# A change to a kernel

A Trainium2 kernel in raw Bass. Each change is traced through the code before it is run; then its result is given, and at the end why.

## The inputs

From the reference program:

~~~python
kernel_name = 'mk_adj_preln_d4_adj_r2_f394b6'
~~~

The reference program's inputs, by name, type and shape:

~~~text
x: float32 [32, 256, 128]
adj: int32 [32, 256, 256]
L0_gnn_W_msg: float32 [128, 128]
L0_gnn_W_upd: float32 [128, 128]
L0_gnn_bias: float32 [128]
L1_gnn_W: float32 [128, 128]
L1_gnn_b: float32 [128]
L1_gnn_a: float32 [64, 1]
L2_gnn_W1: float32 [64, 128]
L2_gnn_b1: float32 [64]
L2_gnn_g1: float32 [64]
L2_gnn_be1: float32 [64]
L2_gnn_W2: float32 [1, 64]
L2_gnn_b2: float32 [1]
L2_gnn_Wg: float32 [128, 128]
L2_gnn_bg: float32 [128]
L2_gnn_gg: float32 [128]
L2_gnn_beg: float32 [128]
L2_gnn_Wt: float32 [128, 256]
L2_gnn_bt: float32 [128]
~~~

## The kernel

This version passes the check below. Parts that the changes do not touch are left out, as marked.

~~~python
from contextlib import ExitStack
import concourse.bass as bass
from concourse import mybir
F32 = mybir.dt.float32
BF16 = mybir.dt.bfloat16
I32 = mybir.dt.int32
ALU = mybir.AluOpType
ACT = mybir.ActivationFunctionType
AX_X = mybir.AxisListType.X
P = 128
B = 32
N = 256
F = 128
T = N // P
HEADS = 4
HD = F // HEADS
MID = 64
HALF = N // 2
GROUPS = 4
ROWS = P // GROUPS
STEPS = ROWS // 2
CHUNK = GROUPS * T * HALF
WRAP = N + HALF
RING = 4
PAIR_BANKS = 4
NEG = -9.0e15
EPS = 1e-5
SCORE_SCALE = float(F) ** -0.5
KEPT = STEPS // 2
MADE = STEPS - KEPT
KEPT_SLOTS = 2
SQ_LAG = 3
KEEP_LAG = 3
LINEAR_LAG = 4
PAIRS = float(B * N * N)
BOUNCE_AT = 2
S_OUT_AT, EXP_AT, YG_OUT_AT = 1, 10, 6
FULL_AT, TR_AT, YT_AT, YG_AT = 6, 12, 14, 4
MASK_AT, NORM_AT, TRC_AT, YTC_AT, BY_AT = 11, 14, 1, 5, 10
def wait(eng, sem, count):
    if not isinstance(count, int) or count > 0:
        eng.wait_ge(sem, count)
def sweep(eng, depth, body):
    first = depth + 2 + depth % 2
    for n in range(first):
        body(n, n % 2)
    with eng.Fori(first // 2, B // 2) as pair:
        body(pair * 2, 0)
        body(pair * 2 + 1, 1)
    for n in range(B, B + depth):
        body(n, n % 2)
def is_kept(k):
    return k % 2 == 0
def has(b):
    return not isinstance(b, int) or 0 <= b < B
def build(nc, x, adj, w_msg, w_upd, bias0, w_l1, b_l1, a_l1, w1, b1, g1, be1, w2, b2, wg, bg, gg, beg, wt, bt, out):
    skew = nc.dram_tensor("skew", (T, P, N), F32, kind="Internal")
    kept = nc.dram_tensor("kept", (B * KEPT, P, CHUNK), F32, kind="Internal")
    with ExitStack() as ctx:
        def sb(name, shape, dt=F32):
            return ctx.enter_context(nc.sbuf_tensor(name, shape, dt))
        def sem(name):
            return ctx.enter_context(nc.semaphore(name))
        XR = sb("XR", [P, B * N])
        MN = sb("MN", [P, B * T * N], BF16)
        HT3 = sb("HT3", [P, B * WRAP])
        YG = sb("YG", [P, B * N])
        H = sb("H", [P, 2, T, F])
        HT = sb("HT", [P, 2, N])
        D = sb("D", [P, RING, 2, CHUNK])
        L = sb("L", [P, 2, CHUNK])
        K = sb("K", [P, KEPT_SLOTS, CHUNK])
        AJ = D[:, 0, 0, :].bitcast(I32).rearrange("p (s n) -> p s n", s=2)
        A01 = D[:, 0, 1, :].rearrange("p (s n) -> p s n", s=2)
        ZM = D[:, 1, 0, 0:2 * T * (F + 1)].rearrange("p (s t f) -> p s t f", s=2, t=T)
        ZU = D[:, 1, 1, 0:2 * T * F].rearrange("p (s n) -> p s n", s=2)
        PR = D[:, 0:2, :, :]
        PTA = D[:, 2:4, :, :]
        V = L[:, 0, 0:2 * T * HEADS * (HD + 1)].rearrange("p (s t h d) -> p s t h d", s=2, t=T, h=HEADS)
        TMP = L[:, 1, 0:N]
        EI = L[:, 1, N:N + 2 * T * HEADS].rearrange("p (s t h) -> p s t h", s=2, t=T)
        WJ = YG[:, 0:HEADS * P].rearrange("p (h i) -> p h i", h=HEADS)
        WV = YG[:, 1024:1024 + F + HEADS]
        BV = YG[0:1, 1280:1280 + F + HEADS]
        WM = YG[:, 2048:2048 + 2 * F].rearrange("p (h d) -> p h d", d=HD)
        W01 = YG[:, 2304:2304 + 2 * F]
        B0 = YG[:, 2560:2560 + F]
        WL1 = WV[:, 0:F]
        BL1 = YG[:, 2816:2816 + F]
        AB = YG[:, 2944:2944 + 2 * HD]
        WGN = YG[:, 3008:3008 + F]
        WTN = YG[:, 3136:3136 + 2 * F]
        SD = YG[:, 5120:5120 + B * STEPS]
        SQ = YG[:, 6144:6144 + B * STEPS]
        SM = sb("SM", [P, 1, T * N])
        PT = sb("PT", [P, 1, T * N])
        SM3 = D[:, 0, 0, :].rearrange("p (s n) -> p s n", s=2)
        OUT = D[:, 1, 0, 0:2 * N].rearrange("p (s n) -> p s n", s=2)
        PT3 = D[:, 0, 1, :].rearrange("p (s n) -> p s n", s=2)
        SS = HT[:, 0, :]
        YT = HT[:, 1, :]
        STATS = sb("STATS", [P, B * T * 8])
        ST = STATS[:, 0:B * T * 6]
        MS = STATS[:, B * T * 6:B * T * 7]
        VB = STATS[:, B * T * 7:B * T * 8]
        U = STATS[:, :].rearrange("p (t j) -> p t j", t=T)
        VA = HT[:, 0, 0:B * T]
        RSTD = sb("RSTD", [P, B * T])
        NBIAS = sb("NBIAS", [P, B * T])
        BY = sb("BY", [P, B * 6])
        MV = sb("MV", [P, 4])
        small = sb("small", [P, 64])
        mx = sb("mx", [P, 2, 8])
        rs = sb("rs", [P, 2, 8])
        ident = sb("ident", [P, P])
        eye0 = H[:, 1, 0, :]
        fold = YG[:, 7168:7168 + P]
        ones = sb("ones", [P, P])
        WA = sb("WA", [P, 2 * HEADS])
        CE = sb("CE", [P, 2 * HEADS])
        W1N = YG[0:MID, 7424:7424 + F]
        W1T = sb("W1T", [P, 2 * MID])
        PC = sb("PC", [P, 16])
        W2P = sb("W2P", [P, 2 * ROWS])
        VP = sb("VP", [P, 2 * ROWS])
        WGT = sb("WGT", [P, F])
        WTT = sb("WTT", [P, 2, F])
        BTR = sb("BTR", [1, F])
        PSUM = ctx.enter_context(nc.psum_tensor("PSUM", [P, 4096], F32))
        PW = [PSUM[:, i * 1024:(i + 1) * 1024] for i in range(PAIR_BANKS)]
        PS = [PSUM[:, i * 512:(i + 1) * 512] for i in (6, 7)]
        B1, G1, BE1, W2C, B2C = (PC[:, i:i + 1] for i in range(5))
        BG, GG, BEG = (PC[:, i:i + 1] for i in range(5, 8))
        SCALE1, SHIFT1, C0, SC0 = (PC[:, i:i + 1] for i in range(8, 12))
        SCALEY, SHIFTY = PC[:, 12:13], PC[:, 13:14]
        SLIN = PC[:, 14:15]
        def xr(b, t=None):
            return XR[:, bass.ds(b * N, N)] if t is None else XR[:, bass.ds(b * N + t * F, F)]
        def mn(b, t=None):
            return MN[:, bass.ds(b * T * N, T * N)] if t is None else MN[:, bass.ds(b * T * N + t * N, N)]
        X_LOADS = 4
        x_loaded = [sem(f"x_loaded{i}") for i in range(X_LOADS)]
        par_loaded = sem("par_loaded")
        adj_loaded = [sem(f"adj_loaded{i}") for i in range(2)]
        const_made = sem("const_made")
        prep_pe = sem("prep_pe")
        prep_v = sem("prep_v")
        vchain = sem("vchain")
        vstep = sem("vstep")
        astep = sem("astep")
        pstep = sem("pstep")
        ln_ready = sem("ln_ready")
        sd_ready = sem("sd_ready")
        sd_root = sem("sd_root")
        names = ["h", "t", "ht"]
        R = {}
        for lay in ("0", "1", "2", "3"):
            for nme in names:
                R[nme + lay] = sem(f"{nme}_ready{lay}")
        z0 = sem("z0_ready"); zm0 = sem("zm0_ready"); zu0 = sem("zu0_ready"); a01_ready = sem("a01_ready")
        agg0 = sem("agg0_ready"); deg0 = sem("deg0"); rdeg0 = sem("rdeg0"); o0 = sem("o0"); xr0 = sem("xr0"); st0 = sem("st0")
        ve1 = sem("ve1_ready"); v1 = sem("v1_ready"); ej1 = sem("ej1_ready"); ei1 = sem("ei1_ready"); zmask1 = sem("zmask1"); zl1 = sem("zl1"); mx1 = sem("mx1")
        p1 = sem("p1_ready"); pt1 = sem("pt1_ready"); ptc1 = sem("ptc1_ready"); o1 = sem("o1_ready")
        r1 = sem("r1"); n1 = sem("n1"); xr1 = sem("xr1"); st1 = sem("st1")
        ht3 = sem("ht3")
        diff_a = sem("diff_a"); abs_a = sem("abs_a"); pair_a = sem("pair_a")
        sq_a = sem("sq_a"); out_a = sem("out_a"); stored_a = [sem(f"stored_a{i}") for i in range(2)]; back_b = [sem(f"back_b{i}") for i in range(KEPT_SLOTS)]
        consts_b = sem("consts_b")
        diff_b = sem("diff_b"); abs_b = sem("abs_b"); pair_b = sem("pair_b"); relu_b = [sem("kept_relu_b"), sem("made_relu_b")]; lin_b = sem("lin_b"); direct_b = sem("direct_b"); score_b = sem("score_b")
        s_out = sem("s_out"); skewed = sem("skewed"); zeroed = sem("zeroed"); u_in = sem("u_in")
        full_b = sem("full_b"); mask_b = sem("mask_b"); max_b = sem("max_b"); exp_b = sem("exp_b"); rec_b = sem("rec_b")
        norm_b = sem("norm_b"); tr_b = sem("tr_b"); trc_b = sem("trc_b"); h_b = sem("h_b"); yt_b = sem("yt_b"); ytc_b = sem("ytc_b")
        yg_b = sem("yg_b"); ygs_b = sem("ygs_b"); by_b = sem("by_b")
        bn_y = sem("bn_y"); yl1 = sem("yl1"); yl2 = sem("yl2"); hx = sem("hx"); o2 = sem("o2"); xr2 = sem("xr2"); st2 = sem("st2")
        g3 = sem("g3"); m3 = sem("m3"); mx3 = sem("mx3"); ms3 = sem("ms3"); e3 = sem("e3"); tr3 = sem("tr3"); pt3 = sem("pt3"); hc3 = sem("hc3"); av3 = sem("av3")
        rc3 = sem("rc3"); fin3 = sem("fin3"); stored = [sem(f"stored{i}") for i in range(2)]
        block = ctx.enter_context(nc.Block())
        params = [
            (W01[:, 0:F], w_msg), (W01[:, F:2 * F], w_upd), (WL1[:, :], w_l1),
            (B0[:, :], bias0.rearrange("(a f) -> a f", a=1).broadcast_to([P, F])),
            (BL1[:, :], b_l1.rearrange("(a f) -> a f", a=1).broadcast_to([P, F])),
            (AB[:, :], a_l1.rearrange("d a -> a d").broadcast_to([P, 2 * HD])),
            (W1N[:, :], w1), (WGN[:, :], wg), (WTN[:, :], wt),
            (BTR[:, :], bt.rearrange("(a f) -> a f", a=1)),
            (B2C, b2.rearrange("(a f) -> a f", a=1).broadcast_to([P, 1])),
            (BG, bg.rearrange("(p a) -> p a", a=1)), (GG, gg.rearrange("(p a) -> p a", a=1)),
            (BEG, beg.rearrange("(p a) -> p a", a=1)),
        ]
        for half in range(2):
            rows = slice(half * MID, (half + 1) * MID)
            params += [(PC[rows, 0:1], b1.rearrange("(p a) -> p a", a=1)),
                       (PC[rows, 1:2], g1.rearrange("(p a) -> p a", a=1)),
                       (PC[rows, 2:3], be1.rearrange("(p a) -> p a", a=1)),
                       (PC[rows, 3:4], w2.rearrange("a p -> p a"))]
        @block.sync
        def _(sp):
            per = B // X_LOADS
            for i in range(X_LOADS):
                src = x[i * per:(i + 1) * per].rearrange("b (t p) f -> p (b t) f", p=P)
                dst = XR[:, i * per * N:(i + 1) * per * N].rearrange("p (g f) -> p g f", f=F)
                sp.dma_start(dst, src).then_inc(x_loaded[i], 16)
                if i == 0:
                    for dst, src in params:
                        with nc.allow_non_contiguous_dma(reason="a few parameters"):
                            sp.dma_start(dst, src).then_inc(par_loaded, 16)
            def known(value):
                return value if isinstance(value, int) else sp.snap(value)
            def load_adj(b, s):
                start, used = known(b * (N * N)), known(b - 1)
                wait(sp, a01_ready, used)
                sp.dma_start(AJ[:, s, :].rearrange("p (t j) -> p t j", t=T),
                             bass.AP(adj.tensor, start, [[N, P], [P * N, T], [1, N]])).then_inc(adj_loaded[s], 16)
            for b in range(2):
                load_adj(b, b)
            with sp.Fori(1, B // 2) as pair:
                load_adj(pair * 2, 0)
                load_adj(pair * 2 + 1, 1)
            def keep(b):
                for m in range(KEPT):
                    start, ready = known(b * (KEPT * P * CHUNK)), known(b * KEPT + m + 1)
                    sp.wait_ge(out_a, ready)
                    sp.dma_start(bass.AP(kept, start + m * P * CHUNK, [[CHUNK, P], [1, CHUNK]]),
                                 L[:, m % 2, :]).then_inc(stored_a[m % 2], 16)
            with sp.Fori(0, B) as b:
                keep(b)
            for i in range(2):
                sp.wait_ge(stored_a[i], 16 * B * KEPT // 2)
            sp.wait_ge(zeroed, 1)
            sp.dma_start(skew[:, :, :].rearrange("t p j -> p t j"), U[:, :, :]).then_inc(skewed, 16)
            sp.wait_ge(skewed, 16)
            def back(b, m):
                start, used = known(b * (KEPT * P * CHUNK)), known(b * STEPS + 2 * (m - KEPT_SLOTS) + 1)
                wait(sp, score_b, used)
                sp.dma_start(K[:, m % KEPT_SLOTS, :],
                             bass.AP(kept, start + m * P * CHUNK, [[CHUNK, P], [1, CHUNK]])).then_inc(back_b[m % KEPT_SLOTS], 16)
            def bounce(b):
                sp.wait_ge(s_out, b + 1)
                sp.dma_start(bass.AP(skew, 1, [[N + 1, P], [1, HALF]]), SS[:, 0:HALF]).then_inc(skewed, 16)
                sp.dma_start(bass.AP(skew, P * N + 1, [[N + 1, P], [1, HALF - 1]]), SS[:, HALF + 1:N]).then_inc(skewed, 16)
                sp.wait_ge(skewed, b * 32 + 48)
                sp.dma_start(U[:, :, :], skew[:, :, :].rearrange("t p j -> p t j")).then_inc(u_in, 16)
            def second_pass(b):
                for m in range(KEPT):
                    back(b, m)
                    if m == BOUNCE_AT and has(b - 1):
                        bounce(b - 1)
# ... lines 247 to 250 left out
            def store(b, s):
                start, ready = known(b * (N * F)), known(b + 1)
                sp.wait_ge(fin3, ready)
                sp.dma_start(bass.AP(out.tensor, start, [[F, P], [P * F, T], [1, F]]),
                             OUT[:, s, :].rearrange("p (t f) -> p t f", t=T)).then_inc(stored[s], 16)
# ... lines 256 to 261 left out
        def _(pool):
            pool.memset(ident[:, :], 0.0).then_inc(const_made, 1)
            pool.memset(fold[:, :], 0.0).then_inc(const_made, 1)
            pool.wait_ge(const_made, 2)
            pool.affine_select(out=ident[:, :], in_=ident[:, :], compare_op=ALU.not_equal, fill=1.0,
                               base=0, pattern=[[-1, P]], channel_multiplier=1).then_inc(const_made, 1)
            for n, off in enumerate((0, MID, -MID)):
                pool.affine_select(out=fold[:, :], in_=fold[:, :], compare_op=ALU.not_equal, fill=1.0,
                                   base=off, pattern=[[-1, P]], channel_multiplier=1).then_inc(const_made, 1)
                pool.wait_ge(const_made, 4 + n)
            pool.memset(ones[:, :], 1.0).then_inc(const_made, 1)
        @block.scalar
        def _(act):
            def root(n):
                act.wait_ge(sd_ready, n)
                act.activation(VA, VA, ACT.Sqrt).then_inc(sd_root, 1)
            def normalised(b, s, free, ready):
                wait(act, *free)
                for t in range(T):
                    ins = act.activation(H[:, s, t, :], xr(b, t), ACT.Relu,
                                         bias=NBIAS[:, bass.ds(b * T + t, 1)], scale=RSTD[:, bass.ds(b * T + t, 1)])
                ins.then_inc(ready, 1)
# ... lines 284 to 313 left out
                def transposed_out(t):
                    if has(b):
                        act.wait_ge(pt1, b * T + t + 1)
                        wait(act, o1, b - 1)
                        act.activation(PTA[:, s, t, :], PW[2][:, :], ACT.Copy).then_inc(ptc1, 1)
# ... lines 319 to 342 left out
            def layer2(n, u):
                if has(n):
                    normalised(n, u, (R["t2"], n - 1), R["h2"])
            sweep(act, 0, layer2)
            def first_pass(b):
                for k in range(STEPS):
                    n = b * STEPS + k
                    act.wait_ge(diff_a, n + 1)
                    act.activation(D[:, k % RING, :, :], D[:, k % RING, :, :], ACT.Abs,
                                   accum_out=SD[:, bass.ds(n, 1)]).then_inc(abs_a, 1)
                    if k >= SQ_LAG:
                        squares(b, k - SQ_LAG)
                    elif has(b - 1):
                        squares(b - 1, k - SQ_LAG + STEPS)
            def squares(b, k):
                n = b * STEPS + k
                if is_kept(k):
                    act.wait_ge(out_a, b * KEPT + k // 2 + 1)
                else:
                    act.wait_ge(pair_a, n + 1)
                act.activation(PW[k % PAIR_BANKS], PW[k % PAIR_BANKS], ACT.Square,
                               accum_out=SQ[:, bass.ds(n, 1)]).then_inc(sq_a, 1)
# ... lines 365 to 372 left out
            def relus(b, k):
                if is_kept(k):
                    m = k // 2
                    wait(act, lin_b, b * KEPT + m)
                    act.wait_ge(back_b[m % KEPT_SLOTS], (b * (KEPT // KEPT_SLOTS) + m // KEPT_SLOTS + 1) * 16)
                    source = K[:, m % KEPT_SLOTS, :]
                else:
                    wait(act, score_b, b * STEPS + k - 1)
                    act.wait_ge(pair_b, b * MADE + k // 2 + 1)
                    source = PW[k // 2 % 2]
                act.activation(L[:, k % 2, :], source, ACT.Relu, bias=SHIFT1, scale=SCALE1).then_inc(relu_b[k % 2], 1)
# ... lines 384 to 397 left out
            def act_tail(b, k):
                if k == YG_OUT_AT and has(b - 1):
                    act.wait_ge(yg_b, b)
                    act.activation(YG[:, bass.ds((b - 1) * N, N)], PS[1][:, N:2 * N], ACT.Identity, bias=BG).then_inc(ygs_b, 1)
                if not has(b):
                    return
                if k == S_OUT_AT:
                    act.wait_ge(score_b, (b + 1) * STEPS)
                    wait(act, skewed, b * 32 + 16 if not isinstance(b, int) or b > 0 else 0)
                    act.activation(SS[:, :], PW[2][:, 0:N], ACT.Identity, bias=C0).then_inc(s_out, 1)
                if k == 6:
# ... lines 409 to 412 left out
                    ins.then_inc(h_b, 1)
                if k == EXP_AT:
                    act.wait_ge(max_b, b + 1)
                    for t in range(T):
# ... lines 417 to 429 left out
            def project(n, u):
                if has(n):
                    wait(act, yl2, n - 1)
                    act.activation(SM3[:, u, 0:N], YG[:, bass.ds(n * N, N)], ACT.Identity, bias=SHIFTY,
                                   scale=SCALEY).then_inc(yl1, 1)
                if has(n - 1):
                    wait(act, o2, n - 2)
                    act.activation(HT[:, 1 - u, :], HT3[:, bass.ds((n - 1) * WRAP, N)], ACT.Copy).then_inc(hx, 1)
# ... lines 438 to 463 left out
        def _(pe):
# ... lines 465 to 471 left out
            def transposes(b, s, bank, h_ready, t_ready):
                pe.wait_ge(h_ready, b + 1)
                for t in range(T):
                    ins = pe.transpose(bank[:, t * P:(t + 1) * P], H[:, s, t, :], ident[:, :])
                ins.then_inc(t_ready, 1)
# ... lines 477 to 529 left out
                def transposed_probabilities(t):
                    b = n - 4
                    if has(b):
                        pe.wait_ge(p1, b * T + t + 1)
                        wait(pe, ptc1, b * T + t)
                        for jt in range(T):
                            for h in range(HEADS):
                                ins = pe.transpose(PW[2][:, (jt * HEADS + h) * P:(jt * HEADS + h + 1) * P],
                                                   PR[:, u, t, h * N + jt * P:h * N + (jt + 1) * P], ident[:, :])
                        ins.then_inc(pt1, 1)
# ... lines 540 to 548 left out
            def layer2(n, u):
                if has(n):
                    wait(pe, ht3, n - 1)
                    transposes(n, u, PS[u], R["h2"], R["t2"])
            sweep(pe, 0, layer2)
            def pair_matmuls(d, channels):
                for c in range(2):
                    for half in range(2):
                        ins = pe.matmul(channels[half * MID:(half + 1) * MID, c * 512:(c + 1) * 512], W1T[:, 0:MID],
                                        d[:, half, c * 512:(c + 1) * 512], start=True, stop=True)
                return ins
            def first_pass(b):
                for k in range(STEPS):
                    n = b * STEPS + k
                    pe.wait_ge(abs_a, n + 1)
                    wait(pe, sq_a, n - PAIR_BANKS + 1)
                    pair_matmuls(D[:, k % RING, :, :], PW[k % PAIR_BANKS]).then_inc(pair_a, 1)
# ... lines 566 to 575 left out
            def score_matmuls(b, k):
                if is_kept(k):
                    pe.wait_ge(lin_b, b * KEPT + k // 2 + 1)
                else:
                    pe.wait_ge(relu_b[1], b * MADE + k // 2 + 1)
                at = ROWS - 1 - 2 * k
                rectified = K[:, k // 2 % KEPT_SLOTS, :] if is_kept(k) else L[:, 1, :]
                for g in range(GROUPS):
                    ins = pe.matmul(PW[2][g * ROWS:(g + 1) * ROWS, 0:N], W2P[:, at:at + ROWS],
                                    rectified[:, g * N:(g + 1) * N], start=False, stop=k == STEPS - 1)
                ins.then_inc(score_b, 1)
            def linear_matmuls(k):
                at = ROWS - 1 - 2 * k
                for half in range(2):
                    for g in range(GROUPS):
                        ins = pe.matmul(PW[2][g * ROWS:(g + 1) * ROWS, 0:N], VP[:, at - half:at - half + ROWS],
                                        D[:, k // 2 % RING, half, g * N:(g + 1) * N], start=k == 1 and half == 0,
                                        stop=False)
                ins.then_inc(direct_b, 1)
# ... lines 595 to 612 left out
            def pe_tail(b, k):
                if k == YG_AT and has(b - 1):
                    pe.wait_ge(ytc_b, b)
                    pe.matmul(PS[1][:, N:2 * N], WGT[:, :], YT[:, :], start=True, stop=True).then_inc(yg_b, 1)
                if not has(b):
                    return
                if k == FULL_AT:
                    pe.wait_ge(u_in, (b + 1) * 16)
                    wait(pe, mask_b, b)
# ... lines 622 to 629 left out
                    ins.then_inc(full_b, 1)
                if k == TR_AT:
                    pe.wait_ge(norm_b, b + 1)
                    wait(pe, ygs_b, b)
# ... lines 634 to 637 left out
                    ins.then_inc(tr_b, 1)
                if k == YT_AT:
                    pe.wait_ge(trc_b, b + 1)
                    pe.wait_ge(h_b, b + 1)
# ... lines 642 to 700 left out
        def _(dve):
            done = [0]
            def chain(ins):
                done[0] += 1
                ins.then_inc(own, 1)
                dve.wait_ge(own, done[0])
            own = vchain
            def ln_stats(b):
                for t in range(T):
                    ins = dve.bn_stats(ST[:, bass.ds((b * T + t) * 6, 6)], xr(b, t))
                return ins
            def ln_finish(n_root, n_ln):
                s = ST[:, :].rearrange("p (g k) -> p g k", k=6)
                chain(dve.tensor_tensor(MS[:, :], s[:, :, 1], s[:, :, 4], ALU.add))
                chain(dve.tensor_tensor(VB[:, :], s[:, :, 1], s[:, :, 4], ALU.subtract))
                chain(dve.tensor_tensor(VA, s[:, :, 2], s[:, :, 5], ALU.add))
                chain(dve.tensor_tensor(VB[:, :], VB[:, :], VB[:, :], ALU.mult))
                chain(dve.tensor_scalar(VA, VA, 1.0 / F, EPS, ALU.mult, ALU.add))
                dve.scalar_tensor_tensor(VA, VB[:, :], 0.25, VA, ALU.mult, ALU.add).then_inc(sd_ready, 1)
                dve.wait_ge(sd_root, n_root)
                chain(dve.reciprocal(RSTD[:, :], VA))
                dve.scalar_tensor_tensor(NBIAS[:, :], MS[:, :], -0.5, RSTD[:, :], ALU.mult, ALU.mult).then_inc(ln_ready, 1)
# ... lines 723 to 819 left out
            def layer2(n, u):
                if has(n):
                    dve.wait_ge(R["t2"], n + 1)
                    dve.tensor_copy(HT3[:, bass.ds(n * WRAP, N)], PS[u][:, 0:N])
                    dve.tensor_copy(HT3[:, bass.ds(n * WRAP + N, HALF)], PS[u][:, 0:HALF]).then_inc(ht3, 1)
            sweep(dve, 0, layer2)
            dve.wait_ge(ht3, B)
            def differences(b, k, slot, halves=(0, 1)):
                for half in halves:
                    at = b * WRAP + 2 * k + half
                    ahead = bass.AP(HT3, at + 1, [[B * WRAP, P], [ROWS, GROUPS], [P - 1, T], [1, HALF]])
                    here = bass.AP(HT3, at, [[B * WRAP, P], [ROWS, GROUPS], [P, T], [0, HALF]])
                    ins = dve.tensor_tensor(D[:, slot, half, :].rearrange("p (g t d) -> p g t d", g=GROUPS, t=T),
                                            ahead, here, ALU.subtract)
                return ins
            def take_out(b, k):
                if not is_kept(k):
                    return
                m = k // 2
                dve.wait_ge(pair_a, b * STEPS + k + 1)
                wait(dve, stored_a[m % 2], (b * (KEPT // 2) + m // 2) * 16)
                dve.tensor_copy(L[:, m % 2, :], PW[k % PAIR_BANKS]).then_inc(out_a, 1)
            def first_pass(b):
                for k in range(STEPS):
                    wait(dve, pair_a, b * STEPS + k - RING + 1)
                    differences(b, k, k % RING).then_inc(diff_a, 1)
                    if k >= KEEP_LAG:
                        take_out(b, k - KEEP_LAG)
                    elif has(b - 1):
                        take_out(b - 1, k - KEEP_LAG + STEPS)
# ... lines 850 to 888 left out
            def second_pass(b):
                for k in range(STEPS):
                    if not is_kept(k):
                        m = k // 2
                        wait(dve, direct_b, b * MADE + m - RING + 1)
                        differences(b, k, m % RING, [0])
                        if k > LINEAR_LAG:
                            linear(b, k - 1 - LINEAR_LAG)
                        elif has(b - 1):
                            linear(b - 1, k - 1 - LINEAR_LAG + STEPS)
                        differences(b, k, m % RING, [1]).then_inc(diff_b, 1)
                    dve_tail(b - 1, k)
            def linear(b, k):
                dve.wait_ge(relu_b[0], b * KEPT + k // 2 + 1)
                both = K[:, k // 2 % KEPT_SLOTS, :]
                dve.scalar_tensor_tensor(both, both, SLIN, L[:, 0, :], ALU.mult, ALU.add).then_inc(lin_b, 1)
            def dve_tail(b, k):
                if k == TRC_AT and has(b - 1):
                    dve.wait_ge(tr_b, b)
                    wait(dve, yt_b, b - 1)
                    dve.tensor_copy(PT[:, 0, :], PS[1][:, :]).then_inc(trc_b, 1)
                if k == YTC_AT and has(b - 1):
                    dve.wait_ge(yt_b, b)
                    wait(dve, yg_b, b - 1)
                    dve.tensor_copy(YT[:, :], PS[1][:, 0:N]).then_inc(ytc_b, 1)
                if k == BY_AT and has(b - 1):
                    dve.wait_ge(ygs_b, b)
                    dve.bn_stats(BY[:, bass.ds((b - 1) * 6, 6)], YG[:, bass.ds((b - 1) * N, N)]).then_inc(by_b, 1)
                if not has(b):
                    return
                if k == MASK_AT:
                    dve.wait_ge(full_b, b + 1)
                    wait(dve, tr_b, b)
                    dve.tensor_tensor(SM[:, 0, :], PS[0][:, :], mn(b), ALU.add).then_inc(mask_b, 1)
                    dve.wait_ge(mask_b, b + 1)
                    dve.tensor_reduce(mx[:, 0, 0:T], SM[:, 0, :].rearrange("p (t j) -> p t j", t=T), AX_X, ALU.max,
                                      negate=True).then_inc(max_b, 1)
                if k == NORM_AT:
                    dve.wait_ge(exp_b, b + 1)
                    dve.reciprocal(rs[:, 0, 2:2 + T], rs[:, 0, 0:T]).then_inc(rec_b, 1)
# ... lines 929 to 999 left out
_INS = ['x', 'adj', 'L0_gnn_W_msg', 'L0_gnn_W_upd', 'L0_gnn_bias', 'L1_gnn_W', 'L1_gnn_b', 'L1_gnn_a',
        'L2_gnn_W1', 'L2_gnn_b1', 'L2_gnn_g1', 'L2_gnn_be1', 'L2_gnn_W2', 'L2_gnn_b2', 'L2_gnn_Wg', 'L2_gnn_bg',
        'L2_gnn_gg', 'L2_gnn_beg', 'L2_gnn_Wt', 'L2_gnn_bt']
def kernel(**inputs):
# ... lines 1004 to 1009 left out
    for name in _INS:
        a = _np.ascontiguousarray(inputs[name])
        arrays[f"in_{name}_dram"] = a
        args.append(nc.dram_tensor(f"in_{name}_dram", a.shape, _mybir.dt.from_np(a.dtype), kind="ExternalInput").ap())
    args.append(nc.dram_tensor("out_dram", (B, N, F), _mybir.dt.float32, kind="ExternalOutput").ap())
# ... lines 1015 to 1018 left out
~~~

## The check

Each version is built for the chip and then run in the instruction-level simulator with its race detector on. The run must end, and the outputs must be finite and agree with the reference within bounds. A version can fail by a data race, a semaphore race, a deadlock, NaN or inf, wrong values, a read of memory that it has not written, or a refusal by the build. The simulator fills memory that was never written with NaN and refuses most reads of bytes that still belong to an earlier tile. The race detector takes semaphore waits and drains, with what follows from them, as order. Queue order serves between TensorE's matmuls and transposes, except in the row-tile case below; on another engine it does not order a compute instruction's write after an earlier compute instruction's read, whatever the distance. It also counts as data races, when nothing orders them, two engines on one PSUM bank and 32-partition quadrant, reads included; two matmuls from different row tiles of one tiling mode into one bank and quadrant; and two Pool instructions in which different Q7 cores both read or both write the same 16 partitions, the cores being counted from each operand's start partition. A wait on an engine's compute instruction covers its earlier compute instructions. Most reads of SBUF or PSUM bytes last written under another tensor's name are refused, padding included.

## Change 1, to the kernel above

~~~diff
--- before.py
+++ after.py
@@ -34,9 +34,9 @@
 LINEAR_LAG = 4
 PAIRS = float(B * N * N)
 BOUNCE_AT = 2
-S_OUT_AT, EXP_AT, YG_OUT_AT = 1, 10, 6
-FULL_AT, TR_AT, YT_AT, YG_AT = 6, 12, 14, 4
-MASK_AT, NORM_AT, TRC_AT, YTC_AT, BY_AT = 11, 14, 1, 5, 10
+S_OUT_AT, EXP_AT, YG_OUT_AT = 1, 9, 4
+FULL_AT, TR_AT, YT_AT, YG_AT = 6, 10, 12, 2
+MASK_AT, NORM_AT, TRC_AT, YTC_AT, BY_AT = 11, 13, 15, 1, 8
 def wait(eng, sem, count):
     if not isinstance(count, int) or count > 0:
         eng.wait_ge(sem, count)
~~~

### Trace

1. The diff has one hunk of constants.
- ACT: `EXP_AT` 10→9, `YG_OUT_AT` 6→4; semaphores `max_b`, `exp_b`, `yg_b`, `ygs_b`; buffer `YG`, bank `PS[1]`.
- PE: `TR_AT` 12→10, `YT_AT` 14→12, `YG_AT` 4→2; `norm_b`, `ygs_b`, `tr_b`, `trc_b`, `h_b`, `ytc_b`, `yg_b`; bank `PS[1]` (bank 7).
- DVE: `NORM_AT` 14→13, `TRC_AT` 1→15, `YTC_AT` 5→1, `BY_AT` 10→8; `tr_b`, `yt_b`, `trc_b`, `ytc_b`, `by_b`; `PT`, `YT`, `BY`.
- No shape, address or wait count changes.

2. Are all new places reached? ROWS = 128 / 4 = 32, STEPS = 16, so k runs 0..15. `TRC_AT` = 15 is the last step and is reached; no block is skipped by its number.

3. Softmax part: ACT's k = 9 waits `max_b >= b+1`, which DVE raises at k = 11. Can DVE reach 11? There it runs `linear(b, 11-1-4 = 6)` and needs `relu_b[0] >= b*8+4`, the relu of k = 6, plus `direct_b >= b*8+5-4+1 = b*8+2`. Both belong to early steps. The exact place of act_tail within ACT's pass is left out, so this wait is plausible but not fully decidable.

4. DVE's norm at k = 13 waits `exp_b >= b+1`, and PE's transposes at k = 10 wait `norm_b >= b+1`. DVE at 13 needs `linear(b, 8)`, which needs the relu of k = 8, and `direct_b >= b*8+3`. Again early steps. PE's pass is left out; nothing printed closes a cycle here.

5. Which batch does each deferred DVE block serve? `second_pass(b)` calls `dve_tail(b - 1, k)`. Take the call argument as t. The block `if k == TRC_AT and has(b - 1)` waits `tr_b >= t` and copies `PS[1]` into `PT` for batch t-1. The block `if k == YTC_AT and has(b - 1)` waits `yt_b >= t`, also for batch t-1. Both sit under the same t, so within one t their order is the order of their k.

6. Before the change, by hand: t = 1, k = 1 copies the probabilities of batch 0 (`trc_b` = 1); k = 5 waits `yt_b >= 1` and copies `YT`. The copy precedes the wait on the product made from it.

7. After the change: t = 0 has `has(-1)` false, so its k = 1 and k = 15 do nothing for these two blocks. `trc_b` stays 0 at the end of t = 0. At t = 1, k = 1 DVE meets `dve.wait_ge(yt_b, 1)`. The copy that raises `trc_b` to 1 is at t = 1, k = 15, later on the same queue.

8. Who raises `yt_b` to 1? The PE block `if k == YT_AT:` begins `pe.wait_ge(trc_b, b + 1)`. For batch 0 that is `trc_b >= 1`. The increment of `yt_b` itself is in left-out lines, but its name and DVE's read of `PS[1][:, 0:N]` place it at the end of this block, behind the printed wait.

9. Could another line supply `trc_b`? The only printed increment is `dve.tensor_copy(PT[:, 0, :], PS[1][:, :]).then_inc(trc_b, 1)` under `TRC_AT`; dve_tail is printed up to the norm block and partly left out after it. The passing values need exactly one increment a batch, since PE waits `b + 1`; a second one would let PE run ahead of the copy. So none is to be expected elsewhere.

10. Does a symbolic b in a hardware loop alter this? `has` then returns true for every trip, and the counts remain t. On any trip with t ≥ 1, k = 1 wants `yt_b >= t`, PE wants `trc_b >= t` for batch t-1, and DVE gives it only at k = 15 of the same t. The cycle holds wherever the loop is peeled. VectorE's queue is strict FIFO by the Trainium skill's PSUM page, so the copy at k = 15 cannot pass the wait at k = 1.

11. Does PE stall earlier in a way that changes the kind? PE stops in batch 0's tail at k = 12 on `trc_b >= 1`. DVE continues until it runs out of PE increments or reaches t = 1, k = 1. Either way both stand still.

12. Could a race come first? Batch 0's mask, exp and norm blocks keep their waits (`full_b`, `max_b`, `exp_b`). `ygs_b` and `yg_b` blocks for batch 0 come after `ytc_b`, which is never raised. No printed access loses its wait before the stall.

13. Weighing: the cycle `yt_b` → `trc_b` → DVE k = 15 behind DVE k = 1 is certain on every schedule. The copy would have had to serve the tail's own batch at k = 15 for the new order to work, and its guard and count still name the previous batch. The forecast is a deadlock.

Verdict before the run: it deadlocks (chance of passing: 3 in 100).

### Result

The version deadlocked.

~~~text
DeadlockException: Deadlock detected!
simulate(): machine quiescent with 5 timeline(s) still parked — deadlock:
  Core 0: DVE waits for PE, PE waits for DVE.
  The program has branches, so an instruction said to be still to come may never run.
  Core 0: DVE is stuck at I-5805 (RegisterAlu, just before kernel.py:913): yt_b (Sem186) is 0 and must be >= 1. PE I-3228 (Matmult, kernel.py:643) would add 1, but comes 2 instructions after I-3226, where PE is stuck; 2 more instructions would add to it.
  Core 0: PE is stuck at I-3226 (EventSemaphore, just before kernel.py:643): trc_b (Sem184) is 0 and must be >= 1. DVE I-6021 (TensorCopy, kernel.py:909) would add 1, but comes 56 instructions after I-5805, where DVE is stuck; 2 more instructions would add to it.
  Core 0: SP is stuck at I-6471 (FusedRegOps, just before kernel.py:234): score_b (Sem172) is 27 and must be >= 29. PE I-3247 (Matmult, kernel.py:584) would add 1, but comes 19 instructions after I-3226, where PE is stuck; 20 more instructions would add to it.
  Core 0: ACT is stuck at I-1392 (EventSemaphore, just before kernel.py:383): score_b (Sem172) is 27 and must be >= 28. PE I-3247 (Matmult, kernel.py:584) would add 1, but comes 19 instructions after I-3226, where PE is stuck; 20 more instructions would add to it.
  Core 0: PL is stuck at I-6456 (EventSemaphore, just after kernel.py:272): barrier_Pool_Activation_PE_DVE_SP_gather (Sem96) is 0 and must be >= 4. SP I-6453 (Drain) would add 1, but comes 44 instructions after I-6471, where SP is stuck; 3 more instructions would add to it.
~~~

## Trying a fix

Step 7 found this fault. DVE waits for `yt_b` 1 at I-5805, under `YTC_AT` = 1; its copy I-6021, under `TRC_AT` = 15, would raise the `trc_b` 1 that holds PE at I-3226. The copy at step 15 must serve batch b: guard `has(b)`, counts `tr_b` b + 1 and `yt_b` b.

~~~diff
--- before.py
+++ after.py
@@ -904,7 +904,7 @@
                 dve.scalar_tensor_tensor(both, both, SLIN, L[:, 0, :], ALU.mult, ALU.add).then_inc(lin_b, 1)
             def dve_tail(b, k):
-                if k == TRC_AT and has(b - 1):
-                    dve.wait_ge(tr_b, b)
-                    wait(dve, yt_b, b - 1)
+                if k == TRC_AT and has(b):
+                    dve.wait_ge(tr_b, b + 1)
+                    wait(dve, yt_b, b)
                     dve.tensor_copy(PT[:, 0, :], PS[1][:, :]).then_inc(trc_b, 1)
                 if k == YTC_AT and has(b - 1):
~~~

The copy for batch b now runs at step 15 of its own tail, one step after `linear(b, 10)` can start being scored, and before the `yt_b` wait at step 1 of the next tail. PE's transposes at step 10 already passed in the failing run. `PT` stays guarded by the previous batch's product, and bank 7 keeps its chain of waits. The risk lies in the left-out drain of the last batches, which must reach step 15, and in later waits not yet exercised. Chance of passing: 88 in 100.

The patched version passed the check.

The run confirms that the cycle is gone and that the last batches drain; the patched version was not run on a chip. The patch cures the fault and keeps every moved constant. "one step after `linear(b, 10)` can start being scored" is false: that linear call, for the pass's batch, comes in the same step 15, just before the tail. `TRC_AT` = 0 under the old guard is another place to mend, not run.

## Why change 1 failed

The deciding rule comes from the code and the message: a wait cannot be met if the increment that it needs, directly or through another engine's wait, stands behind it on its own queue. The Trainium skill's PSUM page gives VectorE a strict FIFO queue, so a chip would hang too. Before the change both deferred blocks served the same batch in one tail, and the copy's place, 1, came before the place of the wait on the product, 5.

The trace in hindsight. The forecast was right and by the real cause; step 7 decided it and holds. Steps 8 and 9 rested partly on left-out lines, namely that the product's increment follows the printed wait on the copy and that no other line supplies the copy's count. The message confirms the first and names a DVE TensorCopy as the next increment of that count. Steps 3 and 4 could not settle the early softmax waits; the failing run met them for batch 0, and the patched version, which keeps the new places, met them for all batches. Step 13 had already named what the order at step 15 needs, a copy that serves the tail's own batch, and the patched version bears that out.

To carry over. When constants move software-pipelined blocks within a step loop, write down for each block which batch its guard and count name, and check on each queue that every block raising a semaphore still precedes the wait that depends on it through another engine.
